# A change to a kernel

A Trainium2 kernel in Tile. Each change is traced through the code before it is run; then its result is given, and at the end why.

## The inputs

The reference program's inputs, by name, type and shape:

~~~text
L0_attn_x: float32 [2, 2048, 256]
L0_attn_means: float32 [8, 256]
L0_attn_prompt_weight: float32 [16, 256]
L0_attn_x_proj_weight: float32 [64, 256]
L0_attn_dt_projs_weight: float32 [256, 32]
L0_attn_dt_projs_bias: float32 [256]
L0_attn_A_logs: float32 [256, 16]
L0_attn_Ds: float32 [256]
L0_ffn_w_gate: float32 [256, 8]
L0_ffn_w1: float32 [8, 256, 512]
L0_ffn_w3: float32 [8, 256, 512]
L0_ffn_w2: float32 [8, 512, 256]
~~~

## The kernel

This version passes the check below. Parts that the changes do not touch are left out, as marked.

~~~python
from contextlib import ExitStack
import concourse.bass as bass
import concourse.tile as tile
from concourse import mybir
from concourse._compat import with_exitstack
from concourse.ap import dram_disjoint_views
from concourse.masks import make_identity, make_upper_triangular
F32 = mybir.dt.float32
BF16 = mybir.dt.bfloat16
I32 = mybir.dt.int32
AF = mybir.ActivationFunctionType
ALU = mybir.AluOpType
AX = mybir.AxisListType
PSUM = bass.MemoryType.PSUM
DRAM = bass.MemoryType.DRAM
P = 128
CH = 512
LN_EPS = 1e-5
NORM_EPS_SQ = 1e-24
LOWEST = -3.0e38
LOG1P = (
    (1.0093577, 1.1060627), (-0.08225194, 3.2574694), (-1.424736, 2.702104), (-2.321687, 0.43240654),
# ... lines 23 to 25 left out
def scan_moe_kernel(
# ... lines 27 to 31 left out
    x_proj_wT: bass.AP,
    dt_wT: bass.AP,
    dt_bias: bass.AP,
    a_logs: bass.AP,
# ... lines 36 to 39 left out
):
    nc = tc.nc
    B, L, D = x.shape
    E = w_up.shape[0]
    K = choosers.shape[2] - E
    NS = prompt_wT.shape[1]
    R = dt_wT.shape[0]
    H = w_down.shape[2] * P // D
    J = L // P
    ND = D // P
    NH = H // P
    NCH = L // CH
    JC = CH // P
    XP = R + 2 * NS
    TS = P
    NT = (2 * B * L - E) // TS + E
    SH = 4
    BJ = B * J
    assert K == E == 8 and R == 32 and L % CH == 0 and H == CH
    NQ = 4
    Q = NS // NQ
    G = P // Q
    assert Q * G == P and G == 32
    cst = ctx.enter_context(tc.tile_pool(name="cst", bufs=1))
    lst = ctx.enter_context(tc.tile_pool(name="lst", bufs=4))
    pre = ctx.enter_context(tc.tile_pool(name="pre", bufs=4))
    prep = ctx.enter_context(tc.tile_pool(name="prep", bufs=2))
    scn = ctx.enter_context(tc.tile_pool(name="scn", bufs=2))
    ffn = ctx.enter_context(tc.tile_pool(name="ffn", bufs=2))
    ps_s = ctx.enter_context(tc.tile_pool(name="ps_s", bufs=1, space=PSUM))
    ps_t = ctx.enter_context(tc.tile_pool(name="ps_t", bufs=2, space=PSUM))
    ps_h = ctx.enter_context(tc.tile_pool(name="ps_h", bufs=1, space=PSUM))
    ps_m = ctx.enter_context(tc.tile_pool(name="ps_m", bufs=2, space=PSUM))
    front = ctx.enter_context(ExitStack())
    tok = front.enter_context(tc.tile_pool(name="tok", bufs=8))
    sml = front.enter_context(tc.tile_pool(name="sml", bufs=1))
    dram = ctx.enter_context(tc.tile_pool(name="dram", bufs=1, space=DRAM))
    w_row = cst.tile([P, NT], I32, name="w_row")
    line_of = [cst.tile([P, J], I32, name=f"line_of{b}") for b in range(B)]
    token_of = cst.tile([P, NT], I32, name="token_of")
    first = [cst.tile([K, NCH], F32, name=f"first{b}") for b in range(B)]
    last = [cst.tile([K, NCH], F32, name=f"last{b}") for b in range(B)]
    ROWS = B * L + TS
    xn_d = dram.tile([ROWS, D + SH], F32, name="xn")
    acc_d = dram.tile([ROWS, D], F32, name="acc")
    bc_d = [
        [dram.tile([2 * NS, CH], F32, name=f"bc{b}_{c}") for c in range(NCH)] for b in range(B)
# ... lines 87 to 89 left out
    KE = K + E
    chosen_by = cst.tile([P, ND, KE], F32, name="chosen_by")
    nc.sync.dma_start(chosen_by, choosers)
    assert KE <= G
    x_rows = [x[b].rearrange("(p j) d -> p j d", j=J) for b in range(B)]
    def load_x(b: int, j0: int, pool=tok):
        xt = pool.tile([P, JC, D + SH], F32, tag="tok", name="xt")
        nc.sync.dma_start(xt[:, :, 0:D], x_rows[b][:, j0 : j0 + JC, :])
        return xt
    xts = [load_x(b, j0) for b in range(B) for j0 in range(0, J, JC)]
    ident = cst.tile([P, P], F32, name="ident")
    make_identity(nc, ident)
    for xt in xts:
        nc.gpsimd.memset(xt[:, :, D:], 0.0)
    before = cst.tile([P, P], F32, name="before")
    make_upper_triangular(nc, before, val=1.0, diag=False)
    ones = cst.tile([P, P], F32, name="ones")
    nc.vector.memset(ones, 1.0)
    mask = cst.tile([P, G], F32, name="mask")
    nc.vector.tensor_reduce(mask, ident.rearrange("p (t n) -> p t n", n=Q), AX.X, ALU.add)
    idx_l = sml.tile([P, BJ, K], F32, name="idx_l")
    nc.gpsimd.iota(
        idx_l, pattern=[[0, BJ], [1, K]], base=-K, channel_multiplier=0,
        allow_small_or_imprecise_dtypes=True,
    )
    BK = B * K
    idx_m = sml.tile([P, BK, J], F32, name="idx_m")
    nc.gpsimd.iota(
        idx_m.rearrange("p (b k) j -> p b k j", b=B), pattern=[[0, B], [1, K], [0, J]], base=-K,
        channel_multiplier=0, allow_small_or_imprecise_dtypes=True,
    )
    keep = sml.tile([P, BK, J], F32, name="keep")
    nc.vector.memset(keep, 1.0)
    nc.vector.memset(keep[:, :, 0:1], 0.0)
    keep2 = sml.tile([P, E, BJ], F32, name="keep2")
    nc.vector.memset(keep2, 1.0)
    nc.vector.memset(keep2[:, :, 0:1], 0.0)
    idx_t = cst.tile([P, NT], F32, name="idx_t")
    nc.gpsimd.iota(
        idx_t, pattern=[[1, NT]], base=0, channel_multiplier=0,
        allow_small_or_imprecise_dtypes=True,
    )
    LC = 8
    idx_p = cst.tile([P, P, LC], BF16, name="idx_p")
    nc.gpsimd.iota(
        idx_p, pattern=[[1, P], [0, LC]], base=0, channel_multiplier=0,
        allow_small_or_imprecise_dtypes=True,
    )
    part_p = cst.tile([P, B], F32, name="part_p")
    nc.gpsimd.iota(
        part_p, pattern=[[P, B]], base=0, channel_multiplier=1, allow_small_or_imprecise_dtypes=True
    )
    part_j = cst.tile([P, J], BF16, name="part_j")
    nc.gpsimd.iota(
        part_j, pattern=[[1, J]], base=1, channel_multiplier=0, allow_small_or_imprecise_dtypes=True
    )
    spare = cst.tile([P, 1], F32, name="spare")
    nc.gpsimd.iota(
        spare, pattern=[[0, 1]], base=B * L + 1, channel_multiplier=1,
        allow_small_or_imprecise_dtypes=True,
    )
    log1p_a = cst.tile([P, len(LOG1P)], F32, name="log1p_a")
    for i, (a, _) in enumerate(LOG1P):
        nc.vector.memset(log1p_a[:, i : i + 1], a)
    zero = cst.tile([P, D + SH], F32, name="zero")
    nc.vector.memset(zero, 0.0)
    te8 = cst.tile([P, NT], F32, name="te8")
    row_p = cst.tile([P, 1], F32, name="row_p")
    nc.gpsimd.iota(
        row_p, pattern=[[0, 1]], base=0, channel_multiplier=1, allow_small_or_imprecise_dtypes=True
    )
    NW = 3
    w13_sb = [cst.tile([P, 2 * ND * H], F32, name=f"w13_{i}") for i in range(NW - 1)]
    w2_sb = [cst.tile([P, NH * D], F32, name=f"w2_{i}") for i in range(NW - 1)]
    at = cst.tile([K, CH], F32, name="at")
    nc.gpsimd.iota(
        at, pattern=[[1, CH]], base=0, channel_multiplier=0, allow_small_or_imprecise_dtypes=True
    )
    begins = cst.tile([K, NCH], F32, name="begins")
    nc.gpsimd.iota(
        begins, pattern=[[-CH, NCH]], base=0, channel_multiplier=0,
        allow_small_or_imprecise_dtypes=True,
    )
    pwT = cst.tile([P, ND, NS], F32, name="pwT")
    nc.sync.dma_start(pwT, prompt_wT.rearrange("(h p) s -> p h s", p=P))
    xpT = cst.tile([P, ND, XP], F32, name="xpT")
    nc.sync.dma_start(xpT, x_proj_wT.rearrange("(h p) c -> p h c", p=P))
    dtT = cst.tile([R, D], F32, name="dtT")
    nc.sync.dma_start(dtT, dt_wT)
    bias = cst.tile([P, ND], F32, name="bias")
    nc.sync.dma_start(bias, dt_bias)
    dcol = cst.tile([P, ND], F32, name="dcol")
    nc.sync.dma_start(dcol, ds_)
    na = cst.tile([P, ND, NS], F32, name="na")
    nc.sync.dma_start(na, a_logs)
    nc.sync.dma_start(xn_d[B * L :, :], zero)
    nc.sync.dma_start(acc_d[B * L :, :], zero[:, 0:D])
    def rsqrt(r, v, shape):
        guess = sml.tile(shape, I32, tag="rs_g", name="rs_g")
        nc.vector.tensor_scalar(guess, v[:].bitcast(I32), 1, None, ALU.logical_shift_right)
        nc.vector.tensor_scalar(
            r[:].bitcast(I32), guess, -1.0, float(0x5F3759DF), ALU.mult, ALU.add
        )
        t = sml.tile(shape, F32, tag="rs_t", name="rs_t")
        for _ in range(3):
            nc.vector.scalar_tensor_tensor(t, v, -0.5, r, ALU.mult, ALU.mult)
            nc.vector.tensor_mul(t, t, r)
            nc.vector.scalar_tensor_tensor(r, t, 1.5, r, ALU.add, ALU.mult)
    sq = sml.tile([P, ND, K], F32, tag="sq_m", name="sq_m")
    nc.vector.tensor_mul(sq, chosen_by[:, :, 0:K], chosen_by[:, :, 0:K])
    pk = ps_m.tile([P, KE + K], F32, tag="m", name="pk")
    for h in range(ND):
        nc.tensor.matmul(pk[:, 0:KE], lhsT=ones, rhs=chosen_by[:, h, :], start=h == 0, stop=h == ND - 1)
    for h in range(ND):
        nc.tensor.matmul(pk[:, KE:], lhsT=ones, rhs=sq[:, h, :], start=h == 0, stop=h == ND - 1)
    chooser = cst.tile([P, ND, G], F32, name="chooser")
    nc.vector.memset(chooser, 0.0)
    nc.vector.scalar_tensor_tensor(
        chooser[:, :, 0:KE], pk[:, 0:KE].unsqueeze(1).to_broadcast([P, ND, KE]), -1.0 / D, chosen_by, ALU.mult,
        ALU.add,
    )
    m_len = sml.tile([P, K], F32, tag="m_len", name="m_len")
    nc.vector.tensor_scalar_max(m_len, pk[:, KE:], NORM_EPS_SQ)
    m_scale = sml.tile([P, K], F32, tag="m_scale", name="m_scale")
    rsqrt(m_scale, m_len, [P, K])
    def small_weights():
        diag = cst.tile([P, ND, P], F32, name="diag")
        for h in range(ND):
            nc.vector.tensor_scalar(diag[:, h, :], ident, dcol[:, h : h + 1], None, ALU.mult)
        cp = cst.tile([K, XP], F32, name="cp")
        nc.vector.memset(cp, 0.0)
        pc = ps_m.tile([K, NS], F32, tag="m", name="pc")
        for h in range(ND):
            nc.tensor.matmul(
                pc, lhsT=chosen_by[:, h, 0:K], rhs=pwT[:, h, :], start=h == 0, stop=h == ND - 1
            )
        nc.vector.tensor_copy(cp[:, R + NS :], pc)
        nc.scalar.activation(na, na, AF.Exp)
        nc.vector.tensor_scalar_mul(na, na, -1.0)
        return diag, cp
    def over(v, last_dim):
        return v.unsqueeze(2).to_broadcast([P, v.shape[1], last_dim])
    def first_of_max(v, m, i):
        n = v.shape[1]
        nc.vector.tensor_reduce(m, v, AX.X, ALU.max)
        c = sml.tile([P, n, K], F32, tag="fm_c", name="fm_c", bufs=2)
        nc.vector.tensor_tensor(c, v, over(m, K), ALU.is_equal)
        nc.vector.tensor_mul(c, c, idx_l[:, 0:n, :])
        nc.vector.tensor_reduce(i, c, AX.X, ALU.min)
    def list_tokens(place, of_batch, width: int, tag: str, factors, between=()):
        n = place.shape[1]
        lo_hi = []
        for what, op, by in (("lo", ALU.bitwise_and, P - 1), ("hi", ALU.logical_shift_right, 7)):
            v = lst.tile([P, n], I32, tag=f"{tag}i", name="v", bufs=1)
            nc.vector.tensor_scalar(v, place, by, None, op)
            f = lst.tile([P, n], BF16, tag=f"{tag}{what}", name="f", bufs=1)
            nc.vector.tensor_copy(f, v)
            lo_hi.append(f)
        lo, hi = lo_hi
        pl = ps_m.tile([P, 2, width], F32, tag="m", name="pl")
        for m in range(n // LC):
            own = slice(m * LC, (m + 1) * LC)
            one, num = factors(width)
            nc.vector.tensor_tensor(
                one, idx_p, lo[:, own].unsqueeze(1).to_broadcast([P, P, LC]), ALU.is_equal
            )
            nc.vector.tensor_tensor(
                num[:, 2], idx_p[:, 0:width, :], hi[:, own].unsqueeze(1).to_broadcast([P, width, LC]),
                ALU.is_equal,
            )
            b = of_batch[m]
            j0 = m * LC % J
            nc.scalar.activation(num[:, 0], num[:, 2], AF.Copy, scale=part_p[:, b : b + 1])
            nc.vector.tensor_mul(
                num[:, 1], num[:, 2],
                part_j[:, j0 : j0 + LC].unsqueeze(1).to_broadcast([P, width, LC]),
            )
            for i in range(LC):
                nc.tensor.matmul(
                    pl, lhsT=one[:, :, i], rhs=num[:, 0:2, :, i],
                    start=m == 0 and i == 0, stop=m == n // LC - 1 and i == LC - 1,
# ... lines 271 to 273 left out
        by_p = lst.tile([P, width], F32, tag=f"{tag}h", name="by_p", bufs=1)
        nc.vector.tensor_scalar_mul(by_p, pl[:, 0, :], float(J))
        tokens = lst.tile([P, width], F32, tag=f"{tag}t", name="tokens", bufs=1)
        nc.vector.tensor_add(tokens, by_p, pl[:, 1, :])
        return tokens
    def front_factors(width: int):
        one = tok.tile([P, P, LC], BF16, tag="tok", name="one")
        num = tok.tile([P, 3, width, LC], BF16, tag="tok", name="num")
        return one, num
    def late_factors(width: int):
        one = lst.tile([P, P, LC], BF16, tag="one", name="one", bufs=1)
        num = lst.tile([P, 3, width, LC], BF16, tag="num", name="num", bufs=1)
        return one, num
    by_chooser = [ps_h.tile([P, CH], F32, tag=f"h{b}", name="by_chooser") for b in range(B)]
    scores = [ps_s.tile([P, JC, JC, G], F32, tag=f"y{b}", name="scores") for b in range(B)]
    st = sml.tile([P, BJ, 6], F32, tag="st", name="st")
    xTs = {}
    def take_stats(k: int):
        for i in range(JC):
            nc.vector.bn_stats(st[:, k * JC + i, :], xts[k][:, i, 0:D])
    def turn_rows(k: int):
        xTs[k] = prep.tile([P, ND, CH], F32, tag="du" if k % 2 else "dl", name="xT")
        for h in range(ND):
            pool, tag = ((ps_m, "m"), (ps_t, "t"))[h]
            pt = pool.tile([P, JC, P], F32, tag=tag, name="pt_x")
            for i in range(JC):
                nc.tensor.transpose(pt[:, i, :], xts[k][:, i, h * P : (h + 1) * P], ident)
            nc.scalar.copy(xTs[k][:, h, :], pt.rearrange("p i t -> p (i t)"))
    def score(ks):
        for h in range(ND):
            for k in ks:
                b, r0 = k * JC // J, k % (J // JC) * G
                nc.tensor.matmul(
                    by_chooser[b][r0 : r0 + G, :], lhsT=chooser[:, h, :], rhs=xTs[k][:, h, :],
                    start=h == 0, stop=h == ND - 1,
                )
    def turn_scores(b: int):
        scT = scn.tile([P, CH], F32, tag="ht", name="scT", bufs=4)
        nc.scalar.copy(scT, by_chooser[b])
        for i in range(JC):
            nc.tensor.transpose(scores[b][:, :, i, :], scT[:, i * P : (i + 1) * P], ident)
    def of_batch(b: int):
        return scores[b].rearrange("p a i c -> p (a i) c")
    def find_norm():
        nm = sml.tile([P, BJ], F32, tag="nm", name="nm")
        nc.vector.tensor_add(nm, st[:, :, 1], st[:, :, 4])
        nc.vector.tensor_scalar_mul(nm, nm, -0.5)
        df = sml.tile([P, BJ], F32, tag="df", name="df")
        nc.vector.tensor_sub(df, st[:, :, 1], st[:, :, 4])
        nc.vector.tensor_mul(df, df, df)
        ve = sml.tile([P, BJ], F32, tag="ve", name="ve")
# ... lines 325 to 327 left out
        rstd = sml.tile([P, BJ], F32, tag="rstd", name="rstd")
        rsqrt(rstd, ve, [P, BJ])
        nr = sml.tile([P, BJ], F32, tag="nr", name="nr")
# ... lines 331 to 349 left out
    def sort_tokens():
        sc = sml.tile([P, BJ, K], F32, tag="sc", name="sc")
        for b in range(B):
            nc.vector.tensor_tensor(
                sc[:, b * J : (b + 1) * J, :], of_batch(b)[:, :, 0:K],
                m_scale.unsqueeze(1).to_broadcast([P, J, K]), ALU.mult,
            )
        bm = sml.tile([P, BJ], F32, tag="bm", name="bm")
        bk = sml.tile([P, BJ], F32, tag="bk", name="bk")
        first_of_max(sc, bm, bk)
        oh = sml.tile([P, BK, J], F32, tag="both", name="oh")
        nc.vector.tensor_tensor(
            oh.rearrange("p (b k) j -> p b k j", b=B), idx_m.rearrange("p (b k) j -> p b k j", b=B),
            bk.rearrange("p (b j) -> p b j", b=B).unsqueeze(2).to_broadcast([P, B, K, J]),
            ALU.is_equal,
        )
        cum = sml.tile([P, BK, J], F32, tag="cum2", name="cum")
        nc.vector.tensor_tensor_scan(
            cum.rearrange("p k j -> p (k j)"), keep.rearrange("p k j -> p (k j)"),
            oh.rearrange("p k j -> p (k j)"), 0.0, ALU.mult, ALU.add,
        )
        tot = sml.tile([P, BK], F32, tag="tot", name="tot")
        nc.vector.tensor_copy(tot, cum[:, :, J - 1])
        pn = ps_m.tile([P, 2 * BK + B], F32, tag="m", name="pn")
        nc.tensor.matmul(pn[:, 0:BK], lhsT=before, rhs=tot, start=True, stop=True)
        nc.tensor.matmul(pn[:, BK : 2 * BK], lhsT=ones, rhs=tot, start=True, stop=True)
        for b in range(B):
            nc.tensor.matmul(
                pn[0:K, 2 * BK + b : 2 * BK + b + 1], lhsT=tot[:, b * K : (b + 1) * K],
                rhs=ones[:, 0:1], start=True, stop=True,
            )
        cnt = sml.tile([P, BK], F32, tag="cnt", name="cnt")
        nc.vector.tensor_copy(cnt, pn[:, BK : 2 * BK])
        base = sml.tile([P, BK], F32, tag="base", name="base")
        for b in range(B):
            own = slice(b * K, (b + 1) * K)
            nc.vector.tensor_tensor_scan(
                base[:, own], ones[:, 0:K], cnt[:, own], 0.0, ALU.mult, ALU.add
            )
        nc.vector.tensor_sub(base, base, cnt)
        nc.vector.scalar_tensor_tensor(base, base, -1.0, pn[:, 0:BK], ALU.add, ALU.add)
        cntT = sml.tile([K, B], F32, tag="cntT", name="cntT")
        nc.vector.tensor_copy(cntT, pn[0:K, 2 * BK : 2 * BK + B])
        po = ps_m.tile([K, B], F32, tag="m", name="po")
        nc.tensor.matmul(po, lhsT=before[0:K, 0:K], rhs=cntT, start=True, stop=True)
        fst = sml.tile([K, B], F32, tag="fst", name="fst")
        nc.vector.tensor_copy(fst, po)
        nc.vector.tensor_tensor(cum, cum, over(base, J), ALU.add)
        nc.vector.tensor_mul(cum, cum, oh)
        posf = sml.tile([P, BJ], F32, tag="posf", name="posf")
        nc.vector.tensor_reduce(
            posf.rearrange("p (b j) -> p b j", b=B),
            cum.rearrange("p (b k) j -> p b j k", b=B), AX.X, ALU.add,
        )
        pos = cst.tile([P, BJ], I32, name="pos")
        nc.vector.tensor_copy(pos, posf)
        for b in range(B):
            nc.vector.tensor_scalar(first[b], begins, fst[:, b : b + 1], None, ALU.add)
            nc.vector.tensor_scalar(last[b], first[b], cntT[:, b : b + 1], None, ALU.add)
        return pos
    def list_rows(b: int, pos):
        own = slice(b * J, (b + 1) * J)
        tokens = list_tokens(
            pos[:, own], [b] * (J // LC), J, "s", late_factors
        )
        nc.vector.tensor_scalar(line_of[b], tokens, -1.0, None, ALU.add)
    lg = sml.tile([P, BJ, E], F32, tag="lg", name="lg")
    oh_e = sml.tile([P, 2, BJ, E], F32, tag="oh", name="oh_e")
    best = [sml.tile([P, BJ], F32, tag=f"best{i}", name="best") for i in range(2)]
    which = [sml.tile([P, BJ], F32, tag=f"which{i}", name="which") for i in range(2)]
    both = sml.tile([P, E, BJ], F32, tag="both", name="both")
    def choose(b: int):
        own = slice(b * J, (b + 1) * J)
# ... lines 423 to 437 left out
    def route():
# ... lines 439 to 441 left out
        cum = sml.tile([P, E, BJ], F32, tag="cum2", name="cum2")
# ... lines 443 to 446 left out
        tot = sml.tile([P, E], F32, tag="tot2", name="tot2")
        nc.vector.tensor_copy(tot, cum[:, :, BJ - 1])
        pn = ps_m.tile([P, 2 * E], F32, tag="m", name="pn2")
# ... lines 450 to 452 left out
        n_i = sml.tile([P, E], I32, tag="n_i", name="n_i")
        nc.vector.tensor_scalar(n_i, pn[:, E:], float(TS - 1), None, ALU.add)
        nc.vector.tensor_scalar(
            n_i, n_i, TS.bit_length() - 1, None, ALU.logical_shift_right
        )
        nt = sml.tile([P, E], F32, tag="nt", name="nt")
        nc.vector.tensor_copy(nt, n_i)
        end = sml.tile([P, E], F32, tag="end", name="end")
        nc.vector.tensor_tensor_scan(end, ones[:, 0:E], nt, 0.0, ALU.mult, ALU.add)
        base = sml.tile([P, E], F32, tag="base2", name="base2")
        nc.vector.tensor_sub(base, end, nt)
        nc.vector.tensor_scalar(base, base, float(TS), -1.0, ALU.mult, ALU.add)
        nc.vector.tensor_add(base, base, pn[:, 0:E])
        nc.vector.tensor_tensor(cum, cum, over(base, BJ), ALU.add)
        at = sml.tile([P, 2, BJ, E], F32, tag="at", name="at_slot")
        for i in range(2):
            nc.vector.tensor_mul(at[:, i], oh[:, i], cum.rearrange("p e j -> p j e"))
        sf = sml.tile([P, 2, BJ], F32, tag="sf", name="sf")
        nc.vector.tensor_reduce(sf, at, AX.X, ALU.add)
        slot = sml.tile([P, 2 * BJ], I32, tag="slot", name="slot")
        nc.vector.tensor_copy(slot, sf.rearrange("p i j -> p (i j)"))
        def find_weights():
            ge = sml.tile([P, NT, E], F32, tag="ge", name="ge")
# ... lines 476 to 478 left out
            te = sml.tile([P, NT], F32, tag="te", name="te")
            nc.vector.tensor_reduce(te, ge, AX.X, ALU.add)
            nc.vector.tensor_scalar_min(te, te, float(E - 1))
            nc.vector.tensor_scalar(te8, te, -float(E), None, ALU.add)
            held = sml.tile([P, NT], F32, tag="held", name="held")
            nc.vector.memset(held[:, 0:NW], 0.0)
            nc.vector.tensor_tensor(held[:, NW:], te[:, NW:], te[:, : NT - NW], ALU.is_equal)
            nc.vector.tensor_scalar(held, held, float(E * P), row_p, ALU.mult, ALU.add)
            nc.vector.scalar_tensor_tensor(w_row, te, float(P), held, ALU.mult, ALU.add)
            for t in tiles[: NW - 1]:
                t.load_up()
                t.load_down()
        def find_shares():
            share = sml.tile([P, BJ, SH], F32, tag="share", name="share")
# ... lines 493 to 501 left out
            for b in range(B):
                nc.sync.dma_start(
                    xn_d[b * L : (b + 1) * L, D:].rearrange("(p j) c -> p j c", j=J),
                    share[:, b * J : (b + 1) * J, :],
                )
        tokens = list_tokens(
            slot, [m * LC // J % B for m in range(2 * BJ // LC)], NT, "e", front_factors,
            [lambda: None, find_weights, lambda: None, find_shares],
        )
        none = sml.tile([P, NT], F32, tag="none", name="none")
        nc.vector.tensor_scalar(none, tokens, 0.0, spare, ALU.is_equal, ALU.mult)
        nc.vector.scalar_tensor_tensor(token_of, tokens, -1.0, none, ALU.add, ALU.add)
    def gather_scan(b: int, c: int):
        xs = pre.tile([P, JC, D + SH], F32, tag="tok", name="xs")
        for i in range(JC):
            q = c * JC + i
            nc.gpsimd.indirect_dma_start(
                out=xs[:, i, :], out_offset=None, in_=xn_d,
                in_offset=bass.IndirectOffsetOnAxis(ap=line_of[b][:, q : q + 1], axis=0),
            )
        return xs
    class Piece:
        def __init__(self, b: int, c: int):
            self.b, self.c = b, c
            self.zs, self.ys, self.bts = [None] * NQ, [None] * ND, [None] * NQ
        def gather(self):
            self.xs = gather_scan(self.b, self.c)
        def turn(self, h: int):
            if h == 0:
                self.u = pre.tile([P, ND, CH], F32, tag="tok", name="u")
            pt = ps_m.tile([P, JC, P], F32, tag="m", name="pt_u")
            for i in range(JC):
                nc.tensor.transpose(pt[:, i, :], self.xs[:, i, h * P : (h + 1) * P], ident)
            nc.scalar.copy(self.u[:, h, :], pt.rearrange("p i t -> p (i t)"))
        def find_members(self):
            b, c = self.b, self.c
            self.member = scn.tile([K, CH], F32, tag="member", name="member", bufs=1)
            nc.vector.tensor_scalar(self.member, at, first[b][:, c : c + 1], None, ALU.is_ge)
            nc.vector.scalar_tensor_tensor(
                self.member, at, last[b][:, c : c + 1], self.member, ALU.is_lt, ALU.mult
            )
        def project(self, h: int):
            if h == 0:
                self.px = ps_m.tile([XP, CH], F32, tag="m", name="px")
            nc.tensor.matmul(
                self.px, lhsT=xpT[:, h, :], rhs=self.u[:, h, :], start=h == 0, stop=False
            )
        def end_projection(self):
            nc.tensor.matmul(self.px, lhsT=cp, rhs=self.member, start=False, stop=True)
            self.xd = prep.tile([XP, CH], F32, tag="xd", name="xd")
            nc.scalar.copy(self.xd, self.px)
            nc.sync.dma_start(bc_d[self.b][self.c], self.xd[R:XP, :])
        def load_z(self, q: int):
            z = scn.tile([P, CH // G, G], F32, tag=f"z{q}", name="z", bufs=1)
            rows = bc_d[self.b][self.c][NS + q * Q : NS + (q + 1) * Q, :]
            nc.sync.dma_start(
                z.rearrange("p a t -> p (a t)"),
                rows.unsqueeze(0).to_broadcast([G, Q, CH]),
            )
            self.zs[q] = z
        def mask_z(self, q: int):
            z = self.zs[q]
            nc.vector.tensor_mul(z, z, mask.unsqueeze(1).to_broadcast([P, CH // G, G]))
        def load_b(self, q: int):
            bt = scn.tile([P, Q, CH], F32, tag="b", name="bt")
            nc.sync.dma_start(
                bt, bc_d[self.b][self.c][q * Q : (q + 1) * Q, :].partition_broadcast(P)
            )
            self.bts[q] = bt
        def step_size(self, h: int):
            if h == 0:
                self.e = pre.tile([P, ND, CH], F32, tag="tok", name="e")
                self.r = pre.tile([P, ND, CH], F32, tag="tok", name="r")
                self.sq = {}
            pd = ps_m.tile([P, CH], F32, tag="m", name="pd")
            nc.tensor.matmul(
                pd, lhsT=dtT[:, h * P : (h + 1) * P], rhs=self.xd[0:R, :], start=True, stop=True
            )
            nc.scalar.activation(self.e[:, h, :], pd, AF.Abs, bias=bias[:, h : h + 1])
            nc.scalar.activation(self.r[:, h, :], pd, AF.Relu, bias=bias[:, h : h + 1])
            nc.scalar.activation(self.e[:, h, :], self.e[:, h, :], AF.Exp, scale=-1.0)
        def square(self, h: int, i: int):
            self.sq[h, i] = scn.tile([P, CH], F32, tag="sq", name="sq", bufs=3)
            nc.scalar.activation(
                self.sq[h, i], self.e[:, h, :], AF.Square, bias=log1p_a[:, i : i + 1]
            )
        def series(self, h: int, i: int):
            if h == 0 and i == 0:
                self.dl = prep.tile([P, ND, CH], F32, tag="dl", name="dl")
                self.du = prep.tile([P, ND, CH], F32, tag="du", name="du")
            dl = self.dl[:, h, :]
            if i < len(LOG1P):
                nc.vector.scalar_tensor_tensor(
                    dl, self.sq.pop((h, i)), LOG1P[i][1], dl if i else self.e[:, h, :],
                    ALU.add, ALU.mult,
                )
            elif i == len(LOG1P):
                nc.vector.scalar_tensor_tensor(
                    dl, dl, LOG1P_C, self.r[:, h, :], ALU.mult, ALU.add
                )
            else:
                nc.vector.tensor_mul(self.du[:, h, :], dl, self.u[:, h, :])
        def begin(self, h: int):
            y = ps_s.tile([P, JC, P], F32, tag=f"y{h}", name=f"y{h}")
            for i in range(JC):
                nc.tensor.matmul(
                    y[:, i, :], lhsT=self.u[:, h, i * P : (i + 1) * P], rhs=diag[:, h, :],
                    start=i == 0, stop=False, skip_group_check=True,
                )
            self.ys[h] = y
        def take_sums(self, h: int):
            if h == 0:
                self.yt = late.tile([P, JC, D], F32, tag="yt", name="yt", bufs=2)
            nc.scalar.copy(self.yt[:, :, h * P : (h + 1) * P], self.ys[h])
        def add_sums(self, to):
            add_rows(
                to,
                [
                    (line_of[self.b][:, self.c * JC + i : self.c * JC + i + 1], self.yt[:, i, :])
                    for i in range(JC)
                ],
            )
    carry = cst.tile([P, NQ, ND, Q], F32, name="carry")
    class Step:
        def __init__(self, piece: Piece, q: int, h: int):
            self.piece, self.q, self.h = piece, q, h
            self.da, self.bu, self.ht = [None] * Q, [None] * Q, [None] * JC
        def decay(self, i: int):
            n = self.q * Q + i
            self.da[i] = scn.tile([P, CH], F32, tag="da", name="da", bufs=6)
            nc.scalar.activation(
                self.da[i], self.piece.dl[:, self.h, :], AF.Exp, scale=na[:, self.h, n : n + 1]
            )
        def feed(self, i: int):
            self.bu[i] = scn.tile([P, CH], F32, tag="bu", name="bu", bufs=3)
            nc.vector.tensor_mul(
                self.bu[i], self.piece.du[:, self.h, :], self.piece.bts[self.q][:, i, :]
            )
        def scan(self, i: int):
            p, q, h = self.piece, self.q, self.h
            if i == 0:
                self.hs = late.tile([P, CH, Q], F32, tag="hs", name="hs", bufs=3)
            start = carry[:, q, h, i : i + 1] if p.c else 0.0
            nc.vector.tensor_tensor_scan(
                self.hs[:, :, i], self.da[i], self.bu[i], start, ALU.mult, ALU.add
            )
        def keep_last(self):
            if self.piece.c < NCH - 1:
                nc.scalar.copy(carry[:, self.q, self.h, :], self.hs[:, CH - 1, :])
        def turn(self, i: int):
            pt = ps_t.tile([P, P // G, P], F32, tag="t", name="pt_s")
            for j in range(P // G):
                t0 = i * P + j * G
                nc.tensor.transpose(
                    pt[:, j, :], self.hs[:, t0 : t0 + G, :].rearrange("p t n -> p (t n)"), ident
                )
            self.ht[i] = scn.tile([P, P // G, P], F32, tag="ht", name="ht", bufs=4)
            nc.scalar.copy(self.ht[i], pt)
        def contract(self, i: int):
            p, q = self.piece, self.q
            for j in range(P // G):
                nc.tensor.matmul(
                    p.ys[self.h][j * G : (j + 1) * G, i, :],
                    lhsT=p.zs[q][:, i * (P // G) + j, :], rhs=self.ht[i][:, j, :],
                    start=False, stop=q == NQ - 1, skip_group_check=True,
                )
    out_rows = out.rearrange("b l d -> (b l) d")
    after = mybir.DependencyInfo(mybir.DependencyClass.Sync, mybir.DependencyReason.DATA)
    behind = mybir.DependencyInfo(mybir.DependencyClass.NoSync, mybir.DependencyReason.DATA)
    adding = []
    def wait_for_adds(ins):
        for other in adding:
            tc.add_manual_dep(ins, other.name, after, reason="rows added")
    def add_rows(to, parts):
        now = []
        for numbers, rows in parts:
            ins = nc.gpsimd.indirect_dma_start(
                out=to, out_offset=bass.IndirectOffsetOnAxis(ap=numbers, axis=0),
                in_=rows, in_offset=None, compute_op=ALU.add,
            ).ins
            for other in now:
                tc.declare_no_dep(ins, other, reason="different rows")
            wait_for_adds(ins)
            now.append(ins)
        adding[:] = now
    up_rows = w_up.rearrange("e p c -> (e p) c")
    down_rows = w_down.rearrange("e p c -> (e p) c")
    class Tile:
        def __init__(self, t: int):
            self.t = t
        def fetch(self, to, rows):
            nc.gpsimd.indirect_dma_start(
                out=to[self.t % NW], out_offset=None, in_=rows,
                in_offset=bass.IndirectOffsetOnAxis(ap=w_row[:, self.t : self.t + 1], axis=0),
                bounds_check=E * P - 1, oob_is_err=False,
            )
        def load_up(self):
            self.fetch(w13_sb, up_rows)
        def load_down(self):
            self.fetch(w2_sb, down_rows)
        def load_rows(self):
            self.xg = ffn.tile([P, D + SH], F32, tag="xg", name="xg_sb", bufs=4)
            nc.gpsimd.indirect_dma_start(
                out=self.xg, out_offset=None, in_=xn_d,
                in_offset=bass.IndirectOffsetOnAxis(ap=token_of[:, self.t : self.t + 1], axis=0),
            )
        def turn(self):
            xg = self.xg
            pt = ps_m.tile([P, ND, P], F32, tag="m", name="pt_g")
            for h in range(ND):
                nc.tensor.transpose(pt[:, h, :], xg[:, h * P : (h + 1) * P], ident)
            self.xT = ffn.tile([P, ND, TS], F32, tag="xT", name="xT")
            nc.scalar.copy(self.xT, pt)
            self.own = ffn.tile([P, 1], F32, tag="own", name="own", bufs=6)
            nc.vector.scalar_tensor_tensor(
                self.own, xg[:, D : D + 1], te8[:, self.t : self.t + 1], xg[:, D + 2 : D + 3],
                ALU.is_equal, ALU.mult,
            )
            nc.vector.tensor_add(self.own, self.own, xg[:, D + 1 : D + 2])
        def up(self, i: int):
            wk = w13_sb[self.t % NW][:, i * ND * H : (i + 1) * ND * H].rearrange(
                "p (h f) -> p h f", h=ND
            )
            p = ps_h.tile([P, NH, TS], F32, tag=f"h{i}", name=f"p{i}_ps")
            for f in range(NH):
                for h in range(ND):
                    nc.tensor.matmul(
                        p[:, f, :], lhsT=wk[:, h, f * P : (f + 1) * P], rhs=self.xT[:, h, :],
                        start=h == 0, stop=h == ND - 1,
                    )
            if i == 0:
                self.p1 = p
                self.s = ffn.tile([P, NH, TS], F32, tag="t", name="t_sb")
                nc.scalar.activation(self.s, p, AF.Tanh, scale=0.5)
            else:
                self.p3 = p
        def silu(self):
            nc.vector.scalar_tensor_tensor(self.s, self.s, 1.0, self.p1, ALU.add, ALU.mult)
        def gate(self):
            self.g = ffn.tile([P, NH, TS], F32, tag="g", name="g")
            nc.vector.scalar_tensor_tensor(self.g, self.s, 0.5, self.p3, ALU.mult, ALU.mult)
        def down(self):
            w2 = w2_sb[self.t % NW].rearrange("p (f d) -> p f d", f=NH)
            py = ps_m.tile([P, D], F32, tag="m", name="py")
            for f in range(NH):
                nc.tensor.matmul(
                    py, lhsT=self.g[:, f, :], rhs=w2[:, f, :], start=f == 0, stop=f == NH - 1
                )
            yo = ffn.tile([P, D], F32, tag="yo", name="yo", bufs=3)
            nc.scalar.activation(yo, py, AF.Copy, scale=self.own)
            add_rows(acc_d, [(token_of[:, self.t : self.t + 1], yo)])
    pieces = [Piece(b, c) for b in range(B) for c in range(NCH)]
    tiles = [Tile(t) for t in range(NT)]
    n_x = len(xts)
    acc_rows = [(acc_d[r : r + CH, :], x.rearrange("b l d -> (b l) d")[r : r + CH, :]) for r in range(0, B * L, CH)]
    def begin_sums(k: int):
        nc.sync.dma_start(*acc_rows[k])
    for k in range(n_x):
        take_stats(k)
# ... lines 761 to 770 left out
    for k in range(n_x - 1):
        normalize(k, True)
    for b in range(B):
        choose(b)
# ... lines 775 to 777 left out
    for t in tiles[:NW]:
        t.load_rows()
    pos = sort_tokens()
    diag, cp = small_weights()
    front.close()
    late = ctx.enter_context(tc.tile_pool(name="late", bufs=1))
    w13_sb.append(late.tile([P, 2 * ND * H], F32, name=f"w13_{NW - 1}"))
    w2_sb.append(late.tile([P, NH * D], F32, name=f"w2_{NW - 1}"))
    tiles[NW - 1].load_up()
    tiles[NW - 1].load_down()
    NSUB = Q
    steps = [Step(p, q, h) for p in pieces for q in range(NQ) for h in range(ND)]
    SP_ = NQ * ND
    later = {}
    now = 0
    def vector_work(t: int):
        for when in sorted(later):
            later[when] = [(u, do) for u, do in later[when] if u > t or do()]
    def part_up(t: int, i: int):
        def do():
            vector_work(t - 1)
            tiles[t].up(i)
            later.setdefault(now + 2, []).append((t, tiles[t].silu if i == 0 else tiles[t].gate))
            if i == 1 and t + NW < NT:
                tiles[t + NW].load_up()
        return do
    def part_down(t: int):
        def do():
            if t + 2 < NT:
                turn_tile(t + 2)
            vector_work(t)
            tiles[t].down()
            if t + NW < NT:
                tiles[t + NW].load_down()
        return do
    def turn_tile(t: int):
        tiles[t].turn()
        if t + NW < NT:
            tiles[t + NW].load_rows()
# ... lines 817 to 825 left out
    def first_series(h: int):
        for i in range(len(LOG1P) + 2):
            if i < len(LOG1P):
                p.square(h, i)
            p.series(h, i)
    lead = [
        [lambda: list_rows(0, pos)], [p.gather], [], [], [], [lambda: p.turn(0)],
        [lambda: p.turn(1), p.find_members],
        [lambda: p.project(0), lambda: p.project(1), p.end_projection],
        [lambda: p.load_b(0), *(lambda q=q: p.load_z(q) for q in range(NQ)), lambda: p.step_size(0)],
        [lambda: p.step_size(1), lambda: first_series(0)], [lambda: first_series(1)],
        [lambda: p.begin(0), lambda: p.begin(1)], [lambda: p.mask_z(0)],
    ]
    ahead = len(lead)
    for n, more in enumerate(lead):
# ... lines 841 to 844 left out
        for _, do in later.pop(now, []):
# ... lines 846 to 853 left out
    on_pe, on_dve = [0.0] * n_all, [0.0] * n_all
    def at_place(step: int, place: int, do, pe: float = 0.0, dve: float = 0.0):
        step, place = step + place // NSUB, place % NSUB
        plan.setdefault((step, place), []).append(do)
        on_pe[step * NSUB + place] += pe
        on_dve[step * NSUB + place] += dve
    for n, p in enumerate(pieces):
        s0 = n * SP_
        for q in range(1, NQ):
            at_place(max(s0 + 2 * q - 3, 0), NSUB - 1 if n or q > 1 else 0, lambda p=p, q=q: p.load_b(q))
        if n:
            s1 = s0 - SP_
            at_place(max(s1 - 1, 0), 1 if n > 1 else 0, p.gather)
            for h in range(ND):
                at_place(s1 + 1, 2 + h, lambda p=p, h=h: p.turn(h), 0.5)
                at_place(s1 + 2, 1 + 2 * h, lambda p=p, h=h: p.project(h), 0.95)
                at_place(s1 + 3 + h, 2 - 2 * h, lambda p=p, h=h: p.step_size(h), 1.0)
                for i, place in enumerate(((17, 18, 20, 21, 23, 25), (19, 22, 24, 26, 28, 30))[h]):
                    if i < len(LOG1P):
                        at_place(s1, place - 2, lambda p=p, h=h, i=i: p.square(h, i))
                    at_place(s1, place, lambda p=p, h=h, i=i: p.series(h, i), 0.0, 0.6)
            at_place(s1 + 2, 0, p.find_members, 0.0, 1.2)
            at_place(s1 + 3, 0, p.end_projection, 0.95)
            for q, load, use in ((0, 16, 22), (1, 20, 27), (2, 29, 33), (3, 37, 41)):
                at_place(s1, load, lambda p=p, q=q: p.load_z(q))
                at_place(s1, use, lambda p=p, q=q: p.mask_z(q), 0.0, 0.6)
            at_place(s1 + 5, NSUB - 1, lambda p=p: p.load_b(0))
            at_place(s0, 3, lambda p=p: p.begin(0), 0.9)
            at_place(s0 + 1, 1, lambda p=p: p.begin(1), 0.9)
        s2 = s0 + SP_
        to = acc_d if n + 1 < len(pieces) else out_rows
        at_place(s2, 0, lambda p=p: p.take_sums(0))
        at_place(s2, 3, lambda p=p: p.take_sums(1))
        at_place(s2 + (n + 1 < len(pieces)), 0 if n + 1 < len(pieces) else 3, lambda p=p, to=to: p.add_sums(to))
    at_place(2, 3, lambda: list_rows(1, pos), 2.5, 4.0)
    for q in range(1, NQ):
        at_place(2 * q - 1, 2, lambda q=q: pieces[0].mask_z(q), 0.0, 0.6)
    for n in range(NSUB * len(steps)):
        on_dve[n] += 1.75
        if n >= NSUB:
            on_pe[n] += (0.0, 0.9, 0.9, 1.1)[n % NSUB]
    PART, PART_DVE = 2.05, 0.5
    left = len(jobs) - ahead
    ratio = (sum(on_pe[:n_places]) + left * PART) / (sum(on_dve[:n_places]) + left * PART_DVE)
    pe_now = dve_now = 0.0
    copied = False
    for k in range(len(steps) + 1):
        step = steps[k] if k < len(steps) else None
        before_ = steps[k - 1] if k else None
        for i in range(NSUB):
            if step:
# ... lines 905 to 911 left out
            if before_:
                if i == 0:
                    before_.keep_last()
                elif i < 3:
                    before_.turn(2 * i - 2)
                    before_.turn(2 * i - 1)
                else:
                    for n in range(JC):
                        before_.contract(n)
# ... lines 921 to 935 left out
            if given == len(jobs) and not copied:
                copied = True
                for r0 in range(0, B * L, L):
                    wait_for_adds(
                        nc.sync.dma_start(out_rows[r0 : r0 + L, :], acc_d[r0 : r0 + L, :]).ins
                    )
    assert not plan and not later and copied
    order = {}
    for ins in traced[start_of_order:]:
        if ins.engine in order:
            tc.add_manual_dep(ins, order[ins.engine].name, behind, reason="in the order of the text")
# ... lines 947 to 951 left out
):
# ... lines 953 to 955 left out
    def columns(v):
        v = np.asarray(v)
        return v.reshape(-1, P, *v.shape[1:]).swapaxes(0, 1)
    def rows(w):
        w = np.asarray(w)
        return w.reshape(w.shape[0], -1, P, w.shape[2]).swapaxes(1, 2).reshape(w.shape[0], P, -1)
# ... lines 962 to 975 left out
    args = [
        nc.dram_tensor(k, v.shape, mybir.dt.from_np(v.dtype), kind="ExternalInput").ap()
# ... lines 978 to 980 left out
    args.append(nc.dram_tensor("out_0_dram", shape, F32, kind="ExternalOutput").ap())
# ... lines 982 to 986 left out
~~~

## The check

Each version is built for the chip and then run in the instruction-level simulator with its race detector on. The run must end, and the outputs must be finite and agree with the reference within bounds. A version can fail by a data race, a semaphore race, a deadlock, NaN or inf, wrong values, a read of memory that it has not written, or a refusal by the build. The simulator fills memory that was never written with NaN and refuses most reads of bytes that still belong to an earlier tile. Tile gives a tile its slot at its first write; tiles of one tag take their slots in the order in which the code first writes them, while other ready work may be reordered; a deadlock over slots is found when the kernel is built. The race detector takes semaphore waits and drains, with what follows from them, as order. Queue order serves between TensorE's matmuls and transposes, except in the row-tile case below; on another engine it does not order a compute instruction's write after an earlier compute instruction's read, whatever the distance. It also counts as data races, when nothing orders them, two engines on one PSUM bank and 32-partition quadrant, reads included; two matmuls from different row tiles of one tiling mode into one bank and quadrant; and two Pool instructions in which different Q7 cores both read or both write the same 16 partitions, the cores being counted from each operand's start partition. A wait on an engine's compute instruction covers its earlier compute instructions. Most reads of SBUF or PSUM bytes last written under another tensor's name are refused, padding included.

## Change 1, to the kernel above

~~~diff
--- before.py
+++ after.py
@@ -54,6 +54,7 @@
     TS = P
     NT = (2 * B * L - E) // TS + E
     SH = 4
+    HC = CH // 2
     BJ = B * J
     assert K == E == 8 and R == 32 and L % CH == 0 and H == CH
     NQ = 4
@@ -174,8 +175,9 @@
     nc.sync.dma_start(pwT, prompt_wT.rearrange("(h p) s -> p h s", p=P))
     xpT = cst.tile([P, ND, XP], F32, name="xpT")
     nc.sync.dma_start(xpT, x_proj_wT.rearrange("(h p) c -> p h c", p=P))
-    dtT = cst.tile([R, D], F32, name="dtT")
-    nc.sync.dma_start(dtT, dt_wT)
+    dtT = cst.tile([XP + R, D], F32, name="dtT")
+    for t in range(2):
+        nc.sync.dma_start(dtT[t * XP : t * XP + R, :], dt_wT)
     bias = cst.tile([P, ND], F32, name="bias")
     nc.sync.dma_start(bias, dt_bias)
     dcol = cst.tile([P, ND], F32, name="dcol")
@@ -213,9 +215,6 @@
     m_scale = sml.tile([P, K], F32, tag="m_scale", name="m_scale")
     rsqrt(m_scale, m_len, [P, K])
     def small_weights():
-        diag = cst.tile([P, ND, P], F32, name="diag")
-        for h in range(ND):
-            nc.vector.tensor_scalar(diag[:, h, :], ident, dcol[:, h : h + 1], None, ALU.mult)
         cp = cst.tile([K, XP], F32, name="cp")
         nc.vector.memset(cp, 0.0)
         pc = ps_m.tile([K, NS], F32, tag="m", name="pc")
@@ -226,7 +225,7 @@
         nc.vector.tensor_copy(cp[:, R + NS :], pc)
         nc.scalar.activation(na, na, AF.Exp)
         nc.vector.tensor_scalar_mul(na, na, -1.0)
-        return diag, cp
+        return cp
     def over(v, last_dim):
         return v.unsqueeze(2).to_broadcast([P, v.shape[1], last_dim])
     def first_of_max(v, m, i):
@@ -523,7 +522,7 @@
     class Piece:
         def __init__(self, b: int, c: int):
             self.b, self.c = b, c
-            self.zs, self.ys, self.bts = [None] * NQ, [None] * ND, [None] * NQ
+            self.zs, self.ys, self.bts, self.uds = [None] * NQ, [None] * ND, [None] * NQ, [None] * ND
         def gather(self):
             self.xs = gather_scan(self.b, self.c)
         def turn(self, h: int):
@@ -542,15 +541,25 @@
             )
         def project(self, h: int):
             if h == 0:
-                self.px = ps_m.tile([XP, CH], F32, tag="m", name="px")
-            nc.tensor.matmul(
-                self.px, lhsT=xpT[:, h, :], rhs=self.u[:, h, :], start=h == 0, stop=False
-            )
+                self.px = ps_m.tile([2 * XP, HC], F32, tag="m", name="px")
+            for t in range(2):
+                nc.tensor.matmul(
+                    self.px[t * XP : (t + 1) * XP, :], lhsT=xpT[:, h, :],
+                    rhs=self.u[:, h, t * HC : (t + 1) * HC], start=h == 0, stop=False,
+                )
         def end_projection(self):
-            nc.tensor.matmul(self.px, lhsT=cp, rhs=self.member, start=False, stop=True)
-            self.xd = prep.tile([XP, CH], F32, tag="xd", name="xd")
+            for t in range(2):
+                nc.tensor.matmul(
+                    self.px[t * XP : (t + 1) * XP, :], lhsT=cp,
+                    rhs=self.member[:, t * HC : (t + 1) * HC], start=False, stop=True,
+                )
+            self.xd = prep.tile([2 * XP, HC], F32, tag="xd", name="xd")
             nc.scalar.copy(self.xd, self.px)
-            nc.sync.dma_start(bc_d[self.b][self.c], self.xd[R:XP, :])
+            for t in range(2):
+                nc.sync.dma_start(
+                    bc_d[self.b][self.c][:, t * HC : (t + 1) * HC],
+                    self.xd[t * XP + R : (t + 1) * XP, :],
+                )
         def load_z(self, q: int):
             z = scn.tile([P, CH // G, G], F32, tag=f"z{q}", name="z", bufs=1)
             rows = bc_d[self.b][self.c][NS + q * Q : NS + (q + 1) * Q, :]
@@ -568,17 +577,27 @@
                 bt, bc_d[self.b][self.c][q * Q : (q + 1) * Q, :].partition_broadcast(P)
             )
             self.bts[q] = bt
+        def size_products(self):
+            self.pd = [ps_m.tile([P, ND, HC], F32, tag="m", name="pd") for _ in range(2)]
+            for h in range(ND):
+                for t in range(2):
+                    nc.tensor.matmul(
+                        self.pd[t][:, h, :], lhsT=dtT[t * XP : t * XP + R, h * P : (h + 1) * P],
+                        rhs=self.xd[t * XP : t * XP + R, :], start=True, stop=True,
+                    )
+            self.r = pre.tile([P, ND, CH], F32, tag="tok", name="r")
+            for h in range(ND):
+                for t in range(2):
+                    nc.scalar.activation(
+                        self.r[:, h, t * HC : (t + 1) * HC], self.pd[t][:, h, :], AF.Identity,
+                        bias=bias[:, h : h + 1],
+                    )
         def step_size(self, h: int):
             if h == 0:
                 self.e = pre.tile([P, ND, CH], F32, tag="tok", name="e")
-                self.r = pre.tile([P, ND, CH], F32, tag="tok", name="r")
                 self.sq = {}
-            pd = ps_m.tile([P, CH], F32, tag="m", name="pd")
-            nc.tensor.matmul(
-                pd, lhsT=dtT[:, h * P : (h + 1) * P], rhs=self.xd[0:R, :], start=True, stop=True
-            )
-            nc.scalar.activation(self.e[:, h, :], pd, AF.Abs, bias=bias[:, h : h + 1])
-            nc.scalar.activation(self.r[:, h, :], pd, AF.Relu, bias=bias[:, h : h + 1])
+            nc.scalar.activation(self.e[:, h, :], self.r[:, h, :], AF.Abs)
+            nc.scalar.activation(self.r[:, h, :], self.r[:, h, :], AF.Relu)
             nc.scalar.activation(self.e[:, h, :], self.e[:, h, :], AF.Exp, scale=-1.0)
         def square(self, h: int, i: int):
             self.sq[h, i] = scn.tile([P, CH], F32, tag="sq", name="sq", bufs=3)
@@ -601,11 +620,14 @@
                 )
             else:
                 nc.vector.tensor_mul(self.du[:, h, :], dl, self.u[:, h, :])
+        def scale(self, h: int):
+            self.uds[h] = scn.tile([P, CH], F32, tag="sq", name="ud", bufs=3)
+            nc.scalar.activation(self.uds[h], self.u[:, h, :], AF.Copy, scale=dcol[:, h : h + 1])
         def begin(self, h: int):
             y = ps_s.tile([P, JC, P], F32, tag=f"y{h}", name=f"y{h}")
             for i in range(JC):
                 nc.tensor.matmul(
-                    y[:, i, :], lhsT=self.u[:, h, i * P : (i + 1) * P], rhs=diag[:, h, :],
+                    y[:, i, :], lhsT=self.uds[h][:, i * P : (i + 1) * P], rhs=ident, is_transpose=True,
                     start=i == 0, stop=False, skip_group_check=True,
                 )
             self.ys[h] = y
@@ -778,7 +800,7 @@
     for t in tiles[:NW]:
         t.load_rows()
     pos = sort_tokens()
-    diag, cp = small_weights()
+    cp = small_weights()
     front.close()
     late = ctx.enter_context(tc.tile_pool(name="late", bufs=1))
     w13_sb.append(late.tile([P, 2 * ND * H], F32, name=f"w13_{NW - 1}"))
@@ -832,9 +854,9 @@
         [lambda: list_rows(0, pos)], [p.gather], [], [], [], [lambda: p.turn(0)],
         [lambda: p.turn(1), p.find_members],
         [lambda: p.project(0), lambda: p.project(1), p.end_projection],
-        [lambda: p.load_b(0), *(lambda q=q: p.load_z(q) for q in range(NQ)), lambda: p.step_size(0)],
+        [lambda: p.load_b(0), *(lambda q=q: p.load_z(q) for q in range(NQ)), p.size_products, lambda: p.step_size(0)],
         [lambda: p.step_size(1), lambda: first_series(0)], [lambda: first_series(1)],
-        [lambda: p.begin(0), lambda: p.begin(1)], [lambda: p.mask_z(0)],
+        [lambda: p.scale(0), lambda: p.begin(0)], [lambda: p.scale(1), lambda: p.begin(1), lambda: p.mask_z(0)],
     ]
     ahead = len(lead)
     for n, more in enumerate(lead):
@@ -864,22 +886,25 @@
         if n:
             s1 = s0 - SP_
             at_place(max(s1 - 1, 0), 1 if n > 1 else 0, p.gather)
+            at_place(s1 + 3, 2, p.size_products, 1.2)
             for h in range(ND):
                 at_place(s1 + 1, 2 + h, lambda p=p, h=h: p.turn(h), 0.5)
-                at_place(s1 + 2, 1 + 2 * h, lambda p=p, h=h: p.project(h), 0.95)
-                at_place(s1 + 3 + h, 2 - 2 * h, lambda p=p, h=h: p.step_size(h), 1.0)
+                at_place(s1 + 2, 1 + 2 * h, lambda p=p, h=h: p.project(h), 0.5)
+                at_place(s1 + 3, 2 + h, lambda p=p, h=h: p.step_size(h))
                 for i, place in enumerate(((17, 18, 20, 21, 23, 25), (19, 22, 24, 26, 28, 30))[h]):
                     if i < len(LOG1P):
                         at_place(s1, place - 2, lambda p=p, h=h, i=i: p.square(h, i))
                     at_place(s1, place, lambda p=p, h=h, i=i: p.series(h, i), 0.0, 0.6)
             at_place(s1 + 2, 0, p.find_members, 0.0, 1.2)
-            at_place(s1 + 3, 0, p.end_projection, 0.95)
+            at_place(s1 + 3, 0, p.end_projection, 0.5)
             for q, load, use in ((0, 16, 22), (1, 20, 27), (2, 29, 33), (3, 37, 41)):
                 at_place(s1, load, lambda p=p, q=q: p.load_z(q))
                 at_place(s1, use, lambda p=p, q=q: p.mask_z(q), 0.0, 0.6)
             at_place(s1 + 5, NSUB - 1, lambda p=p: p.load_b(0))
-            at_place(s0, 3, lambda p=p: p.begin(0), 0.9)
-            at_place(s0 + 1, 1, lambda p=p: p.begin(1), 0.9)
+            for h in range(ND):
+                at_place(s0 - 1 + h, 3 if h == 0 else 0, lambda p=p, h=h: p.scale(h))
+            at_place(s0, 3, lambda p=p: p.begin(0), 0.5)
+            at_place(s0 + 1, 1, lambda p=p: p.begin(1), 0.5)
         s2 = s0 + SP_
         to = acc_d if n + 1 < len(pieces) else out_rows
         at_place(s2, 0, lambda p=p: p.take_sums(0))
~~~

### Trace

1. The hunks, in order.
 - `HC = CH // 2` adds 256.
 - `dtT` becomes `[XP + R, D]` and is filled by two DMAs.
 - `diag` goes, and `small_weights` returns only `cp`.
 - `uds` is added to `Piece`.
 - `px` and `xd` become `[2 * XP, HC]`. Their matmuls and the store to `bc_d` run over `t` in 0, 1.
 - `size_products` writes two `pd` tiles (ps_m, tag `m`) and `r` (pre, tag `tok`).
 - `step_size` reads `r` instead of PSUM.
 - `scale` writes `ud` under scn tag `sq`.
 - `begin` uses an fp32 transpose against `ident`.
 - `lead`, the `at_place` calls and their cost numbers move.

2. Shapes. G = 32, so Q = 4 and NS = 16. R = 32 gives XP = 64. `tag=f"y{h}"` and the `(ps_m, ps_t)[h]` pair give ND = 2, D = 256. `px` is [128, 256] fp32, 1 KiB and one bank. `xd` is [128, 256]. `dtT` has 96 partitions, of which 32 to 63 are never written. The reads are `dtT[t * XP : t * XP + R]`, that is 0..31 and 64..95, exactly the two DMA targets. No unwritten byte is read.

3. Projection. Do two open groups in one bank break each other? `project(0)` issues t=0 with start into partitions 0..63, then t=1 with start into 64..127. The Trainium skill's PSUM page says `first_mm` clears the bank over the written quadrants only, so t=1 clears quadrants 2 and 3 and leaves t=0 alone. `project(1)` adds, and `end_projection` adds with K = 8 and stop. Would the group check object to both being open? `score` already opens groups in several quadrants of one `by_chooser` tile without `skip_group_check`, with h as the outer loop, so quadrant-disjoint groups are accepted there. The outputs start at partitions 0 and 64 with M = 64, legal column positions. Row positions do not differ between t=0 and t=1: K = 128 in `project`, and `cp` and `member` both start at partition 0 in the last one.

4. `xd` and its store. The copy reads all 128 partitions, and each t wrote its 64. The store takes `xd[32:64]` into columns 0..255 and `xd[96:128]` into 256..511 of a [32, 512] `bc_d`. `load_z` and `load_b` read whole rows, overlapping both writes, so they depend on both DMAs. The values match the old layout.

5. `size_products`: row tiles. t=0 uses rows 0..31 and t=1 rows 64..95, each M = 128. `lhsT` and `rhs` start on the same partition in both. Do two row tiles meet in one bank? `self.pd[t][:, h, :]` keeps each t in its own tile of 2*256*4 = 2048 bytes, exactly one bank. The trips are h0 t0 to pd[0], h0 t1 to pd[1], h1 t0 to pd[0], h1 t1 to pd[1]. Each bank sees one row tile only. h1's start clears bits of finished h0 columns, not their data, and nothing accumulates on them afterwards.

6. Bank occupants before and after. ps_m has two slots. pd[0] and pd[1] need both. `px` is last read by the ACT copy into `xd`, which the matmuls need anyway. After `front.close()`, the other `m` users (`pt_u`, `pt_g`, `py`, `pl`) are written and read within one call. `px` is the only tile held across places, from (s1+2, 1) to (s1+3, 0), and `size_products` is at (s1+3, 2). It is therefore closed first. The previous occupant's release comes through its reader on another engine, so a different row tile does not rely on PE queue order. The next occupant waits for the Identity reads.

7. ACT against PE on `pd`. The first Identity reads pd[0] h=0, while matmul h=1 t=0 writes the same bank. All four matmuls precede it in the text, and same-bank pairs of two engines within a tensor are serialized by the tracker. So the read waits for the later matmul too.

8. `r` and `e`. Four Identity pieces cover all of `r` (2 halves by 2 h) with the bias. Then Abs r to e, Relu r in place, Exp of -e. Abs reads before Relu overwrites, and the ACT read-then-write order is a tracked dependency that gets its semaphore. The values are |v+b| and relu(v+b), as before. Identity is among the engine's cheap functions present in every set.

9. Slots of tag `tok` in `pre`, four of them. First writes are now xs, u, r, e. Does `u` live longer? Its last reader was `begin(1)` at (s0+1, 1), and is now `scale(1)` at (s0, 0), or the end of `lead` for piece 0. The next piece's `u` is first written at (s0+1, 2). `e` and `r` end with the series at places up to 30, before s0. The next `r` is at s0+3. No wait points at later text.

10. Tag `sq`, three slots. The table of six places gives len(LOG1P) = 4. Squares fall at 15, 16, 18, 19 and 17, 20, 22, 24, and are consumed by 26. `ud` 0 is written at place 31 and read by `begin(0)` at 35. `ud` 1 is written at 32 and read at 37. The next squares begin at 32 + 15 = 47. At most two are live. In `lead`, the eight squares are consumed by `first_series` before `scale(0)`.

11. Order within one place. In (s1+3, 2), `size_products` is added before the h loop, so it precedes `step_size(0)`. In (s1+3, 3), `square(0, 0)` is appended before `step_size(1)`; it needs only e[:, 0] and the dict made by `step_size(0)`. `square(1, 0)` is at place 17, later. Every `scale(h)` precedes its `begin(h)`.

12. `begin` now. Value: `uds[h]` is u times dcol per channel, and its transpose puts tokens on partitions. This equals u.T @ diag. Output and input are both fp32, as a transpose requires. Bits: i=0 with start clears the bank and writes its 128 columns. i=1..3 without start find clear bits and overwrite. Do they leave bits set for `contract`, which uses start=False? If not, the first contraction would overwrite the D term. The PSUM page of the Trainium skill says an fp32 transpose did set its bits; only 2-byte and 1-byte outputs did not, and the never-accumulates behaviour is for those sizes too. So `contract` adds onto all 512 columns in each quadrant. Whether the simulator models the fp32 case the same way is the remaining doubt.

13. `y` slots. `take_sums(0)` at (s0, 0) precedes `begin(0)` at (s0, 3), and `take_sums(1)` at (s0, 3) precedes `begin(1)` at (s0+1, 1). The first new contraction is at (s0+1, 3). Unchanged.

14. Space: `diag` (1 KiB) goes, `xd` halves, `dtT` keeps its 1 KiB row. Nothing grows. No printed line still reads `diag`. The cost numbers only pace the jobs, and both the totals and `ratio` are formed from the same arrays. The lines that spend them are left out, so the closing assert is not fully traceable.

15. Weighing. No fault was found. The riskiest new access is the start=False accumulation in `contract` on top of fp32 transposes, closed by `start=i == 0` with fp32 operands, whose bits are set. Next come the two row tiles, closed by `self.pd[t]` being separate banks. The forecast is that the version passes, with wrong values as the main alternative.

Verdict before the run: it passes the check (chance of passing: 82 in 100).

### Result

The version passed the check. It also gave the right result on a Trainium2 chip.

## Why change 1 passed

A near version deadlocked:

~~~text
DeadlockException: Deadlock detected!
Tile pt_g_1670 (needed by I-1671, InstMatmult from kernel.py::731) is waiting for a slot of tag 'm' of pool 'ps_m' (bufs=2); all of that tag's slots are held by pd_1656, pd_1657.
Tile z_1880 (needed by I-1881, InstDMACopy from kernel.py::566) is waiting for a slot of tag 'z1' of pool 'scn' (bufs=1); all of that tag's slots are held by z_1024.
If the tiles on a line above must be live at the same time, raise bufs= for their tag or give some of them another tag.
  line 1004, in kernel: with tile.TileContext(nc) as tc:
~~~

From that version to this one:

~~~diff
--- before.py
+++ after.py
@@ -523,5 +523,5 @@
         def __init__(self, b: int, c: int):
             self.b, self.c = b, c
-            self.zs, self.ys, self.bts = [None] * NQ, [None] * ND, [None] * NQ
+            self.zs, self.ys, self.bts, self.uds = [None] * NQ, [None] * ND, [None] * NQ, [None] * ND
         def gather(self):
             self.xs = gather_scan(self.b, self.c)
@@ -586,14 +586,17 @@
                         rhs=self.xd[t * XP : t * XP + R, :], start=True, stop=True,
                     )
+            self.r = pre.tile([P, ND, CH], F32, tag="tok", name="r")
+            for h in range(ND):
+                for t in range(2):
+                    nc.scalar.activation(
+                        self.r[:, h, t * HC : (t + 1) * HC], self.pd[t][:, h, :], AF.Identity,
+                        bias=bias[:, h : h + 1],
+                    )
         def step_size(self, h: int):
             if h == 0:
                 self.e = pre.tile([P, ND, CH], F32, tag="tok", name="e")
-                self.r = pre.tile([P, ND, CH], F32, tag="tok", name="r")
                 self.sq = {}
-            for t in range(2):
-                pd = self.pd[t][:, h, :]
-                own = slice(t * HC, (t + 1) * HC)
-                nc.scalar.activation(self.e[:, h, own], pd, AF.Abs, bias=bias[:, h : h + 1])
-                nc.scalar.activation(self.r[:, h, own], pd, AF.Relu, bias=bias[:, h : h + 1])
+            nc.scalar.activation(self.e[:, h, :], self.r[:, h, :], AF.Abs)
+            nc.scalar.activation(self.r[:, h, :], self.r[:, h, :], AF.Relu)
             nc.scalar.activation(self.e[:, h, :], self.e[:, h, :], AF.Exp, scale=-1.0)
         def square(self, h: int, i: int):
@@ -619,11 +622,11 @@
                 nc.vector.tensor_mul(self.du[:, h, :], dl, self.u[:, h, :])
         def scale(self, h: int):
-            self.ud = scn.tile([P, CH], F32, tag="sq", name="ud", bufs=3)
-            nc.scalar.activation(self.ud, self.u[:, h, :], AF.Copy, scale=dcol[:, h : h + 1])
+            self.uds[h] = scn.tile([P, CH], F32, tag="sq", name="ud", bufs=3)
+            nc.scalar.activation(self.uds[h], self.u[:, h, :], AF.Copy, scale=dcol[:, h : h + 1])
         def begin(self, h: int):
             y = ps_s.tile([P, JC, P], F32, tag=f"y{h}", name=f"y{h}")
             for i in range(JC):
                 nc.tensor.matmul(
-                    y[:, i, :], lhsT=self.ud[:, i * P : (i + 1) * P], rhs=ident, is_transpose=True,
+                    y[:, i, :], lhsT=self.uds[h][:, i * P : (i + 1) * P], rhs=ident, is_transpose=True,
                     start=i == 0, stop=False, skip_group_check=True,
                 )
~~~

The pass rests on how long the two slots of `ps_m` tag `m` stay held. `size_products` takes both for its `pd` tiles. All four `AF.Identity` copies into `self.r` stand in the same call, so both banks are released before any later `m` tile is needed, and `step_size` reads only SBUF.

The near version read `self.pd[t][:, h, :]` inside `step_size`. Both `pd` tiles hold columns for h = 0 and h = 1, so `step_size(1)`, one place after `size_products`, kept both alive. The message names this: `pt_g_1670` waits while `pd_1656` and `pd_1657` hold all slots. Likely `Tile.turn` fell between the two calls. With each engine kept in the order of the text, its transposes and `nc.scalar.copy(self.xT, pt)` precede the reads that would free a slot. The `z1` line is likely a consequence, since `z_1024` is released by `contract` matmuls behind the stuck transpose. The rule comes from the message and from the manual dependencies in the code.

`self.uds[h]` protects another order: `scale(1)` is placed at (s0, 0), before `begin(0)` at (s0, 3). With one `self.ud`, `begin(0)` of every later piece would transpose channel half 1, giving wrong values (not run; the build stopped first).

The trace in hindsight. The forecast was right. Step 6 decided it: `pd` needs both slots, `px` is closed first and the next occupant waits only for the Identity reads. It did not say outright that those reads must precede every other `m` tile in the text.

Step 10 is false at "At most two are live": at place 19 the squares (1, 0), (0, 2) and (0, 3) are live, three in all, which equals `bufs=3`, taking each place in the order of the `at_place` calls. Step 11 checked that each `scale(h)` precedes its `begin(h)`, but not that `scale(1)` precedes `begin(0)`.

The simulator pass and the right chip result settle step 12's doubt about accumulating on fp32 transposes. Step 14 left the closing assert open on left-out lines; the pass settles it.

To carry over. When one call fills every slot of a PSUM tag, check that the last reader of each tile comes, in the text, before the next first write of that tag. When a value is made in one scheduled call and used in another, check that no second maker under the same attribute falls between them.
